# A change to a kernel

A Trainium2 kernel in raw Bass. Each change is traced through the code before it is run; then its result is given, and at the end why.

## The inputs

The reference program's inputs, by name, type and shape:

~~~text
x: float32 [8, 64, 64, 96]
L0_conv_in_proj_w: float32 [384, 96]
L0_conv_conv_w: float32 [192, 1, 3, 3]
L0_conv_conv_b: float32 [192]
L0_conv_x_proj_w: float32 [4, 38, 192]
L0_conv_dt_projs_w: float32 [4, 192, 6]
L0_conv_dt_projs_b: float32 [4, 192]
L0_conv_A_logs: float32 [768, 16]
L0_conv_Ds: float32 [768]
L0_conv_out_norm_w: float32 [192]
L0_conv_out_norm_b: float32 [192]
L0_conv_out_proj_w: float32 [96, 192]
L1_attn_Wqkv: float32 [96, 288]
L1_attn_bqkv: float32 [288]
L1_attn_Wff: float32 [96, 96]
L1_attn_bff: float32 [96]
L1_ffn_W1: float32 [384, 96]
L1_ffn_b1: float32 [384]
L1_ffn_W2: float32 [96, 384]
L1_ffn_b2: float32 [96]
~~~

## The kernel

This version passes the check below. Parts that the changes do not touch are left out, as marked.

~~~python
import concourse.bass as bass
from concourse import mybir
from contextlib import ExitStack
FP32 = mybir.dt.float32
BF16 = mybir.dt.bfloat16
FP16 = mybir.dt.float16
FP8 = mybir.dt.float8e5
ALU = mybir.AluOpType
ACT = mybir.ActivationFunctionType
ds = bass.ds
H = W = 64
L = H * W
C = 96
DI = 192
NSTATE = 16
RANK = 6
NK = 4
HEADS = 6
TILES = 3
SEG = 1024
NSEG = L // SEG
CH = 512
NCH = L // CH
SPLIT = 3
FF = 4 * C
PAD = H + 2
def at(ap, i):
    if isinstance(i, int):
        return ap[:, i]
    rest = "".join(f" d{n}" for n in range(len(ap.shape) - 2))
    if not rest:
        return ap[:, ds(i, 1)]
    names = rest.split()
    return ap[:, ds(i, 1)].rearrange(f"p o{rest} -> p (o {names[0]})" + "".join(" " + n for n in names[1:]))
def memory(nc, ctx):
    def sb(name, shape, dt=FP32):
        return ctx.enter_context(nc.sbuf_tensor(name, shape, dt))
    def ps(name, shape, dt=FP32):
        return ctx.enter_context(nc.psum_tensor(name, shape, dt))
    def sem(name):
        return ctx.enter_context(nc.semaphore(name))
    return sb, ps, sem
def phase1(nc, a, scan_in, gn, NP):
    ctx = ExitStack()
    with ctx:
# ... lines 46 to 87 left out
        NJ = TILES * NCH
        CHAIN = 5
        block = ctx.enter_context(nc.Block())
        @block.sync
        def _(sp):
            for dst, src in ((w_in[:, :, :], a["w_in_x"]), (gmat[:, :], a["gmat"]), (ident[:, :], a["ident"]),
                             (taps[:, :, :], a["taps"]), (cbias[:, :], a["conv_b"])):
                sp.dma_start(dst, src).then_inc(w_loaded, 16)
            sp.sem_inc(stored0, 32)
            sp.sem_inc(stored, 48)
            with sp.Fori(0, NP) as p:
                sp.wait_ge(proj_mm, p * NJ + 1)
                for i in range(2):
                    sp.dma_start(xin[:, i, :], a["xT"][:, ds((p * 2 + i) * L, L)]).then_inc(x_loaded, 16)
                for t in range(TILES):
                    q = p * TILES + t
                    sp.wait_ge(stored0, q * 16 + 32)
                    sp.wait_ge(silu_done, q * NCH + NCH + 4)
                    sp.wait_ge(flip_dve, q * 2 + 2)
                    sp.sem_inc(sp_tick, 1)
                    sp.wait_ge(flip_pool, q + 1)
                    for k in range(NK):
                        src = at(order[0][:, :, :], q % 2) if k == 0 else order[k][:, :]
                        dst = scan_in[ds((p * NK + k) * NSEG, NSEG), :, t, :].rearrange("s p j -> p s j")
                        sp.dma_start(dst, src.rearrange("p (s j) -> p s j", s=NSEG)).then_inc(stored0 if k == 0 else stored, 16)
            sp.wait_ge(pad_zeroed, 2)
            for s in range(2):
                for t in range(TILES):
                    sp.dma_start(scan_in[NP * NK * NSEG + s, :, t, :], zeros[:, :]).then_inc(zero_stored, 16)
            sp.wait_ge(zero_stored, 16 * 2 * TILES)
            sp.wait_ge(stored0, 16 * NP * TILES + 32)
            sp.wait_ge(stored, 48 * (NP * TILES + 1))
        @block.gpsimd
        def _(pool):
            nc.gpsimd.memset(padded[:, :, :, :], 0.0).then_inc(pad_zeroed, 1)
            nc.gpsimd.memset(zeros[:, :], 0.0).then_inc(pad_zeroed, 1)
            with pool.Fori(0, NP * TILES) as q:
                pool.wait_ge(silu_done, q * NCH + NCH + 4)
                pool.wait_ge(stored, q * 48 + 48)
                pool.sem_inc(pool_tick, 1)
                nc.gpsimd.tensor_copy(order[2][:, ::-1], at(order[0][:, :, :], q % 2)).then_inc(flip_pool, 1)
        @block.vector
        def _(dve):
            nc.vector.memset(eps[:, :], 1e-5).then_inc(diag_made, 1)
            dve.wait_ge(w_loaded, 80)
            for c in range(2):
                for tap in range(9):
                    nc.vector.tensor_scalar(diag[:, c, tap, :], ident[:, :], taps[:, c, tap:tap + 1], None,
                                            ALU.mult).then_inc(diag_made, 1)
            dve.sem_inc(proj_mm, 1)
            with dve.Fori(0, NP) as p:
                dve.wait_ge(x_loaded, p * 32 + 32)
                for i in range(2):
                    for c in range(NCH):
                        last = nc.vector.bn_stats(bst[:, i, c, :], xin[:, i, c * CH:(c + 1) * CH])
                last.then_inc(small, 1)
                dve.wait_ge(small, p * CHAIN + 1)
                dve.sem_inc(dve_tick, 1)
                for i in range(2):
                    last = nc.vector.bn_aggr(mv[:, i, :], bst[:, i, :, :].rearrange("p c s -> p (c s)"))
                last.then_inc(small, 1)
                dve.wait_ge(stat_mm, p * 2 + 1)
                nc.vector.tensor_copy(gmean[:, :], pstat[:, 0, :]).then_inc(small, 1)
                dve.wait_ge(small, p * CHAIN + 3)
                nc.vector.tensor_tensor(dev[:, :], mv[:, :, 0], gmean[:, :], ALU.subtract).then_inc(small, 1)
                dve.wait_ge(small, p * CHAIN + 4)
                nc.vector.tensor_tensor(dev[:, :], dev[:, :], dev[:, :], ALU.mult).then_inc(gn_done, 1)
                dve.wait_ge(gn_done, p * 3 + 1)
                nc.vector.tensor_tensor(wvar[:, :], dev[:, :], mv[:, :, 1], ALU.add).then_inc(small, 1)
                dve.wait_ge(sd_done, p + 1)
                nc.vector.reciprocal(gn[:, 0, ds(p * 2, 2)], gsd[:, :]).then_inc(gn_done, 1)
                dve.wait_ge(gn_done, p * 3 + 2)
                nc.vector.scalar_tensor_tensor(gn[:, 1, ds(p * 2, 2)], gmean[:, :], -1.0, gn[:, 0, ds(p * 2, 2)],
                                               ALU.mult, ALU.mult).then_inc(gn_done, 1)
                for t in range(TILES):
                    q = p * TILES + t
                    dve.wait_ge(silu_done, q * NCH + NCH + 4)
                    dve.wait_ge(stored, q * 48 + 48)
                    x0 = at(order[0][:, :, :], q % 2).rearrange("p (h w) -> p w h", h=H)
                    nc.vector.tensor_copy(order[1][:, :].rearrange("p (w h) -> p w h", w=W), x0).then_inc(flip_dve, 1)
                    dve.wait_ge(flip_dve, q * 2 + 1)
                    nc.vector.tensor_copy(order[3][:, :], order[1][:, ::-1]).then_inc(flip_dve, 1)
        @block.scalar
        def _(act):
            act.wait_ge(pad_zeroed, 1)
            act.sem_inc(proj_out, 3)
            act.sem_inc(silu_done, 4)
            with act.Fori(0, NP) as p:
                act.wait_ge(stat_mm, p * 2 + 2)
                act.wait_ge(diag_made, 1)
                nc.scalar.activation(gsd[:, :], pstat[:, 1, :], ACT.Sqrt, bias=eps[:, :]).then_inc(sd_done, 1)
                act.wait_ge(gn_done, p * 3 + 3)
                for i in range(2):
                    nc.scalar.activation(xin[:, i, :], xin[:, i, :], ACT.Identity, bias=gn[:, 1, ds(p * 2 + i, 1)],
                                         scale=gn[:, 0, ds(p * 2 + i, 1)]).then_inc(normed, 1)
                for j in range(NJ):
                    t, c = divmod(j, NCH)
                    act.wait_ge(proj_mm, p * NJ + j + 2)
                    if c == 0:
                        act.wait_ge(conv_mm, p * NJ + NCH * (t + 1))
                    nc.scalar.activation(padded[:, t, 1 + 8 * c:9 + 8 * c, 1:W + 1],
                                         pproj[:, j % 3, :].rearrange("p (h w) -> p h w", w=W),
                                         ACT.Identity).then_inc(proj_out, 1)
                for j in range(NJ):
                    t, c = divmod(j, NCH)
                    act.wait_ge(conv_mm, p * NJ + NJ + j + 1)
                    if c == 0:
                        act.wait_ge(stored0, (p * TILES + t) * 16 + 16)
                    nc.scalar.activation(at(order[0][:, :, :], (p * TILES + t) % 2)[:, c * CH:(c + 1) * CH],
                                         pconv[:, j % 4, :], ACT.Silu,
                                         bias=cbias[:, t // 2:t // 2 + 1]).then_inc(silu_done, 1)
        @block.tensor
        def _(pe):
            pe.wait_ge(w_loaded, 80)
            pe.wait_ge(diag_made, 19)
            pe.sem_inc(conv_mm, NJ)
            with pe.Fori(0, NP) as p:
                pe.wait_ge(small, p * CHAIN + 2)
                nc.tensor.matmul(pstat[:, 0, :], gmat[:, :], mv[:, :, 0], start=True, stop=True).then_inc(stat_mm, 1)
                pe.wait_ge(small, p * CHAIN + 5)
                nc.tensor.matmul(pstat[:, 1, :], gmat[:, :], wvar[:, :], start=True, stop=True).then_inc(stat_mm, 1)
                pe.wait_ge(normed, p * 2 + 2)
                for j in range(NJ):
                    t, c = divmod(j, NCH)
                    pe.wait_ge(proj_out, p * NJ + j + 1)
                    cols = slice(c * CH, (c + 1) * CH)
                    if t < 2:
                        last = nc.tensor.matmul(pproj[:, j % 3, :], w_in[:, 0, :], xin[:, t, cols], start=True, stop=True)
                    else:
                        nc.tensor.matmul(pproj[:, j % 3, :], w_in[:, 1, :], xin[:, 0, cols], start=True, stop=False)
                        last = nc.tensor.matmul(pproj[:, j % 3, :], w_in[:, 2, :], xin[:, 1, cols], start=False, stop=True)
                    last.then_inc(proj_mm, 1)
                for j in range(NJ):
                    t, c = divmod(j, NCH)
                    if c == 0:
                        pe.wait_ge(proj_out, p * NJ + NCH * (t + 1) + 3)
                    pe.wait_ge(silu_done, p * NJ + j + 1)
                    for tap in range(9):
                        dy, dx = divmod(tap, 3)
                        last = nc.tensor.matmul(pconv[:, j % 4, :], diag[:, t // 2, tap, :],
                                                padded[:, t, 8 * c + dy:8 * c + dy + 8, dx:dx + W],
                                                start=(tap == 0), stop=(tap == 8))
                    last.then_inc(conv_mm, 1)
def phase2(nc, a, scan_in, scan_out, NP):
    NS = NP * NK * NSEG
    LEAD = 3
    RING = 4
    FIRST_USES = 2 + TILES + LEAD
    Z_AT = 2
    PROJECT_AT = (4, 6)
    DT_AT = 7
    SPLIT_AT = (11, 13, 15)
    STEP_USES = TILES * (NSTATE + 1) + len(PROJECT_AT)
    HN, HP, HY, HS = 1, 4, 4, 2
    def uses_before(s, t, n, kind, last):
        extra = sum(1 for at_ in PROJECT_AT if at_ < n) if last else 0
        return s * STEP_USES + t * (NSTATE + 1) + (FIRST_USES + n + (n > Z_AT) + extra + (kind != "C"))
    ctx = ExitStack()
    with ctx:
        sb, ps, sem = memory(nc, ctx)
        x = sb("x", [128, 2, TILES, SEG])
        dt = sb("dt", [128, 2 * TILES, SEG])
        dtx = sb("dtx", [128, 2 * TILES, SEG])
        partsB = sb("partsB", [SPLIT * 32, 2, SEG], BF16)
        partsC = sb("partsC", [SPLIT * 32, 2, SEG], BF16)
        xdbl = sb("xdbl", [96, SEG])
        hi = sb("hi", [96, SEG], BF16)
        mid = sb("mid", [96, SEG], BF16)
        lo = sb("lo", [96, SEG], BF16)
        rest = sb("rest", [96, SEG])
        tail = sb("tail", [128, SEG])
        relu = sb("relu", [128, SEG])
        dA = sb("dA", [128, RING, SEG])
        h = sb("h", [128, RING, SEG])
        Cb = sb("Cb", [128, RING, SEG])
        prod = sb("prod", [128, RING, SEG])
        ybuf = sb("ybuf", [128, SEG])
        state = sb("state", [128, TILES * NSTATE])
        sel = sb("sel", [96, TILES, NSTATE, 128], BF16)
        ident = sb("ident", [128, 128])
        wx = sb("wx", [128, TILES, 96])
        wdt = sb("wdt", [2 * RANK, 128])
        bdt = sb("bdt", [128, NK * TILES])
        Aneg = sb("Aneg", [128, NK * TILES * NSTATE])
        bc = ps("bc", [128, 2, SEG])
        shared = ps("shared", [128, SEG])
        ysum = ps("ysum", [128, SEG])
        c_loaded = sem("c_loaded")
        a_ready = sem("a_ready")
        x_loaded = sem("x_loaded")
        wx_loaded = sem("wx_loaded")
        wdt_loaded = sem("wdt_loaded")
        parts_loaded = sem("parts_loaded")
        bc_ready = sem("bc_ready")
        shared_full = sem("shared_full")
        shared_free = sem("shared_free")
        hi_done = sem("hi_done")
        split_done = sem("split_done")
        sp_self = sem("sp_self")
        sp_done = sem("sp_done")
        dt_done = sem("dt_done")
        dtx_done = sem("dtx_done")
        exp_done = sem("exp_done")
        u_done = sem("u_done")
        scan_done = sem("scan_done")
        st_done = sem("st_done")
        p_done = sem("p_done")
        y_done = sem("y_done")
        y_evac = sem("y_evac")
        y_stored = sem("y_stored")
        block = ctx.enter_context(nc.Block())
        @block.sync
        def _(sp):
            for dst, src in ((sel[:, :, :, :], a["sel"]), (ident[:, :], a["ident"]), (bdt[:, :], a["dt_b"]),
                             (Aneg[:, :], a["A_logs"])):
                sp.dma_start(dst, src).then_inc(c_loaded, 16)
            def load_x(s, slot):
                sp.dma_start(at(x[:, :, :, :], slot), scan_in[ds(s, 1), :, :, :].rearrange("o p t j -> p (o t) j")
                             ).then_inc(x_loaded, 16)
            def order_of(s):
                return (s // NSEG) % NK
            def load_wx(s):
                sp.dma_start(wx[:, :, :], a["wx"][ds(order_of(s), 1), :, :, :].rearrange("o p t m -> p (o t) m")
                             ).then_inc(wx_loaded, 16)
            def load_wdt(q):
                sp.dma_start(wdt[:, :], a["wdt"][ds(order_of(q // TILES) * TILES + q % TILES, 1), :, :]
                             .rearrange("o p m -> (o p) m")).then_inc(wdt_loaded, 16)
            def stack_parts(slot):
                for part, src in enumerate((hi, mid, lo)):
                    for dst, row in ((partsB, 32), (partsC, 64)):
                        sp.dma_start(at(dst[32 * part:32 * part + 32, :, :], slot), src[row:row + 32, :]
                                     ).then_inc(parts_loaded, 16)
            load_x(0, 0)
            load_wx(0)
            load_wdt(0)
            sp.sem_inc(y_stored, 32)
            sp.wait_ge(x_loaded, 16)
            load_x(1, 1)
            sp.wait_ge(shared_full, 1)
            load_wx(1)
            sp.wait_ge(split_done, 3)
            stack_parts(0)
            for q in range(TILES):
                sp.wait_ge(shared_full, 2 + q)
                load_wdt(q + 1)
            sp.wait_ge(parts_loaded, 96)
            sp.wait_ge(split_done, 6)
            stack_parts(1)
            with sp.Fori(0, NS) as s:
                sp.wait_ge(dtx_done, s * TILES + TILES)
                sp.wait_ge(shared_full, s * STEP_USES + FIRST_USES)
                sp.wait_ge(x_loaded, s * 16 + 32)
                load_x(s + 2, s % 2)
                load_wx(s + 2)
                with sp.Fori(0, TILES) as t:
                    q = s * TILES + t
                    sp.wait_ge(shared_full, uses_before(s, t, Z_AT, "z", False) + 1)
                    load_wdt(q + 4)
                    sp.wait_ge(y_evac, q + 2)
                    sp.dma_start(scan_out[ds(s, 1), :, ds(t, 1), :].rearrange("o p t j -> (o p) (t j)"), ybuf[:, :]
                                 ).then_inc(y_stored, 16)
                sp.wait_ge(split_done, s * 3 + 9)
                stack_parts(s % 2)
            sp.wait_ge(x_loaded, 16 * (NS + 2))
            sp.wait_ge(wx_loaded, 16 * (NS + 2))
            sp.wait_ge(wdt_loaded, 16 * (NS * TILES + 4))
            sp.wait_ge(parts_loaded, 96 * (NS + 2))
            sp.wait_ge(y_stored, 16 * (NS * TILES + 2))
        @block.tensor
        def _(pe):
            def project(slot, halves=(0, 1)):
                for half in halves:
                    cols = slice(half * CH, half * CH + CH)
                    for t in range(TILES):
                        rhs = at(x[:, :, t, :], slot)[:, cols]
                        last = nc.tensor.matmul(shared[0:96, cols], wx[:, t, :], rhs,
                                                start=(t == 0), stop=(t == TILES - 1))
                last.then_inc(shared_full, 1)
            def spread_dt():
                for half in range(2):
                    cols = slice(half * CH, half * CH + CH)
                    last = nc.tensor.matmul(shared[:, cols], wdt[:, :], xdbl[0:2 * RANK, cols], start=True, stop=True)
                last.then_inc(shared_full, 1)
            def broadcast(parts, out, q, n):
                kind, slot = q % TILES, (q // TILES) % 2
                for half in range(2):
                    cols = slice(half * CH, half * CH + CH)
                    last = nc.tensor.matmul(out[:, cols], at(sel[:, :, n, :], kind), at(parts[:, :, cols], slot),
                                            start=True, stop=True)
                return last
            pe.sem_inc(y_done, HY - 1)
            pe.wait_ge(c_loaded, 64)
            pe.wait_ge(wx_loaded, 16)
            pe.wait_ge(x_loaded, 16)
            project(0)
            for half in range(2):
                nc.tensor.matmul(ysum[:, half * CH:half * CH + CH], ident[:, :],
                                 x[:, 0, 0, half * CH:half * CH + CH], start=True, stop=False)
            for t in range(TILES):
                pe.wait_ge(wdt_loaded, 16 + 16 * t)
                pe.wait_ge(shared_free, 1 + t)
                spread_dt()
            pe.wait_ge(wx_loaded, 32)
            pe.wait_ge(x_loaded, 32)
            pe.wait_ge(shared_free, 1 + TILES)
            project(1)
            pe.wait_ge(parts_loaded, 96)
            for n in range(LEAD):
                pe.wait_ge(shared_free, 2 + TILES + n)
                broadcast(partsC, shared, 0, n).then_inc(shared_full, 1)
                if n >= 2:
                    pe.wait_ge(scan_done, n - 1 + HN)
                broadcast(partsB, bc[:, n % 2, :], 0, n).then_inc(bc_ready, 1)
            def add_product(n):
                for half in range(2):
                    cols = slice(half * CH, half * CH + CH)
                    last = nc.tensor.matmul(ysum[:, cols], ident[:, :], prod[:, n % RING, cols],
                                            start=(n == 0), stop=(n == NSTATE - 1))
                last.then_inc(y_done, 1)
            def tile(s, t, last):
                q = s * TILES + t
                for n in range(NSTATE):
                    ahead = n + LEAD
                    qa, na = (q, ahead) if ahead < NSTATE else (q + 1, ahead - NSTATE)
                    if ahead == NSTATE:
                        pe.wait_ge(parts_loaded, s * 96 + 192)
                    pe.wait_ge(shared_free, uses_before(s, t, n, "C", last))
                    broadcast(partsC, shared, qa, na).then_inc(shared_full, 1)
                    pe.wait_ge(scan_done, q * NSTATE + (n + 2 + HN))
                    broadcast(partsB, bc[:, na % 2, :], qa, na).then_inc(bc_ready, 1)
                    if n == Z_AT:
                        pe.wait_ge(wdt_loaded, q * 16 + 64)
                        pe.wait_ge(shared_free, uses_before(s, t, n, "z", last))
                        spread_dt()
                    if last and n in PROJECT_AT:
                        pe.wait_ge(wx_loaded, s * 16 + 48)
                        pe.wait_ge(x_loaded, s * 16 + 48)
                        pe.wait_ge(shared_free, uses_before(s, t, n, "projection", last))
                        project(s % 2, (PROJECT_AT.index(n),))
                    pe.wait_ge(p_done, q * NSTATE + (n + HP))
                    if n == 1:
                        pe.wait_ge(y_evac, q + 1)
                    add_product((n - 1) % NSTATE)
            with pe.Fori(0, NS) as s:
                with pe.Fori(0, TILES - 1) as t:
                    tile(s, t, False)
                tile(s, TILES - 1, True)
            pe.wait_ge(p_done, NS * TILES * NSTATE + HP)
            add_product(NSTATE - 1)
        @block.scalar
        def _(act):
            nc.scalar.preload_act_table_set("natural_log_exp_and_others")
            act.wait_ge(c_loaded, 64)
            nc.scalar.activation(Aneg[:, :], Aneg[:, :], ACT.Exp).then_inc(a_ready, 1)
            act.wait_ge(a_ready, 1)
            nc.scalar.activation(Aneg[:, :], Aneg[:, :], ACT.Copy, scale=-1.0).then_inc(a_ready, 1)
            act.wait_ge(a_ready, 2)
            act.sem_inc(st_done, HS)
            def take_projection(cols=slice(0, SEG)):
                nc.scalar.activation(xdbl[:, cols], shared[0:96, cols], ACT.Copy).then_inc(shared_free, 1)
            def take_z(q):
                col = ((q // (NSEG * TILES)) % NK) * TILES + q % TILES
                nc.scalar.activation(tail[:, :], shared[:, :], ACT.Abs, bias=bdt[:, ds(col, 1)]).then_inc(sp_self, 1)
                nc.scalar.activation(relu[:, :], shared[:, :], ACT.Relu, bias=bdt[:, ds(col, 1)]).then_inc(shared_free, 1)
            def tail_exp(q):
                act.wait_ge(sp_self, q * 2 + 1)
                nc.scalar.activation(tail[:, :], tail[:, :], ACT.Exp, scale=-1.0).then_inc(sp_self, 1)
            def tail_ln(q):
                act.wait_ge(sp_self, q * 2 + 2)
                nc.scalar.activation(tail[:, :], tail[:, :], ACT.Ln, bias=1.0).then_inc(sp_done, 1)
            def take_y(q):
                act.wait_ge(y_done, q * NSTATE + HY)
                act.wait_ge(y_stored, q * 16 + 16)
                nc.scalar.activation(ybuf[:, :], ysum[:, :], ACT.Copy).then_inc(y_evac, 1)
            def decay(q, n):
                col = ((q // (NSEG * TILES)) % NK) * (TILES * NSTATE) + (q % TILES) * NSTATE + n
                nc.scalar.activation(dA[:, n % RING, :], at(dt[:, :, :], q % (2 * TILES)),
                                     ACT.Exp, scale=Aneg[:, ds(col, 1)]).then_inc(exp_done, 1)
            def take_c(n):
                nc.scalar.activation(Cb[:, n % RING, :], shared[:, :], ACT.Copy).then_inc(shared_free, 1)
            act.wait_ge(shared_full, 1)
            take_projection()
            act.wait_ge(shared_free, 1)
            nc.scalar.activation(hi[:, :], xdbl[:, :], ACT.Copy).then_inc(hi_done, 1)
            for q in range(TILES):
                act.wait_ge(shared_full, 2 + q)
                if q:
                    act.wait_ge(dt_done, q)
                take_z(q)
                tail_exp(q)
                tail_ln(q)
            act.wait_ge(shared_full, 2 + TILES)
            act.wait_ge(split_done, 3)
            take_projection()
            act.wait_ge(shared_free, 2 + TILES)
            act.wait_ge(parts_loaded, 96)
            nc.scalar.activation(hi[:, :], xdbl[:, :], ACT.Copy).then_inc(hi_done, 1)
            act.wait_ge(dt_done, 1)
            for n in range(LEAD):
                decay(0, n)
                act.wait_ge(shared_full, 3 + TILES + n)
                take_c(n)
            def tile(s, t, last):
                q = s * TILES + t
                for n in range(NSTATE):
                    ahead = n + LEAD
                    qa, na = (q, ahead) if ahead < NSTATE else (q + 1, ahead - NSTATE)
                    if ahead == NSTATE:
                        act.wait_ge(dt_done, q + 2)
                    act.wait_ge(scan_done, q * NSTATE + (n + HN))
                    decay(qa, na)
                    if n == 1:
                        take_y(q)
                    if n - 1 == Z_AT:
                        act.wait_ge(shared_full, uses_before(s, t, n - 1, "z", last) + 1)
                        act.wait_ge(dt_done, q + TILES)
                        take_z(q + TILES)
                    if last and n - 1 in PROJECT_AT:
                        half = PROJECT_AT.index(n - 1)
                        act.wait_ge(shared_full, uses_before(s, t, n - 1, "projection", last) + 1)
                        act.wait_ge(split_done, s * 3 + 6)
                        take_projection(slice(half * CH, half * CH + CH))
                    act.wait_ge(shared_full, uses_before(s, t, n, "C", last) + 1)
                    act.wait_ge(p_done, q * NSTATE + (n + HP))
                    take_c(na)
                    if n % 2:
                        act.wait_ge(scan_done, q * NSTATE + (n + 1 + HN))
                        nc.scalar.activation(
                            state[:, ds(t * NSTATE + (n - 1), 2)],
                            h[:, (n - 1) % RING:(n - 1) % RING + 2, SEG - 1:SEG].rearrange("p n o -> p (n o)"),
                            ACT.Copy).then_inc(st_done, 1)
                    if n == Z_AT + 2:
                        tail_exp(q + TILES)
                    if n == Z_AT + 4:
                        tail_ln(q + TILES)
                    if last and n == PROJECT_AT[1] + 1:
                        act.wait_ge(shared_free, uses_before(s, t, n, "C", last))
                        act.wait_ge(parts_loaded, s * 96 + 192)
                        nc.scalar.activation(hi[:, :], xdbl[:, :], ACT.Copy).then_inc(hi_done, 1)
            with act.Fori(0, NS) as s:
                with act.Fori(0, TILES - 1) as t:
                    tile(s, t, False)
                tile(s, TILES - 1, True)
            take_y(NS * TILES)
        @block.vector
        def _(dve):
            dve.sem_inc(scan_done, HN)
            def tile(q, t, first_segment):
                dve.wait_ge(dtx_done, q + 1)
                for n in range(NSTATE):
                    dve.wait_ge(bc_ready, q * NSTATE + (n + 1))
                    nc.vector.tensor_tensor(bc[:, n % 2, :], bc[:, n % 2, :], at(dtx[:, :, :], q % (2 * TILES)),
                                            ALU.mult).then_inc(u_done, 1)
                    dve.wait_ge(exp_done, q * NSTATE + (n + 1))
                    dve.wait_ge(p_done, q * NSTATE + (n - 3 + HP))
                    dve.wait_ge(st_done, q * (NSTATE // 2) + (n // 2 - 1 + HS))
                    dve.wait_ge(u_done, q * NSTATE + (n + 1))
                    nc.vector.tensor_tensor_scan(h[:, n % RING, :], dA[:, n % RING, :], bc[:, n % 2, :],
                                                 0.0 if first_segment else state[:, ds(t * NSTATE + n, 1)],
                                                 ALU.mult, ALU.add).then_inc(scan_done, 1)
            with dve.Fori(0, NP * NK) as order:
                with dve.Fori(0, TILES) as t:
                    tile(order * (NSEG * TILES) + t, t, True)
                with dve.Fori(1, NSEG) as seg:
                    with dve.Fori(0, TILES) as t:
                        tile((order * NSEG + seg) * TILES + t, t, False)
            dve.wait_ge(p_done, NS * TILES * NSTATE + HP)
            dve.wait_ge(st_done, NS * TILES * NSTATE // 2 + HS)
            dve.sem_inc(scan_done, 1)
        @block.gpsimd
        def _(pool):
            nc.gpsimd.memset(prod[:, RING - 1, :], 0.0).then_inc(p_done, HP)
            def split(step, parts=3):
                if parts in (0, 3):
                    nc.gpsimd.tensor_tensor(mid[:, :], xdbl[:, :], hi[:, :], ALU.subtract).then_inc(split_done, 1)
                if parts in (1, 3):
                    nc.gpsimd.tensor_tensor(rest[:, :], xdbl[:, :], hi[:, :], ALU.subtract).then_inc(split_done, 1)
                if parts in (2, 3):
                    pool.wait_ge(split_done, step * 3 + 2)
                    nc.gpsimd.tensor_tensor(lo[:, :], rest[:, :], mid[:, :], ALU.subtract).then_inc(split_done, 1)
            def make_dt(q):
                nc.gpsimd.tensor_tensor(at(dt[:, :, :], q % (2 * TILES)), tail[:, :], relu[:, :], ALU.add
                                        ).then_inc(dt_done, 1)
            def make_dtx(q, xs, xt):
                pool.wait_ge(dt_done, q + 1)
                nc.gpsimd.tensor_tensor(at(dtx[:, :, :], q % (2 * TILES)), at(dt[:, :, :], q % (2 * TILES)),
                                        at(x[:, :, :, :].rearrange("p s t j -> p (s t) j"), xs * TILES + xt),
                                        ALU.mult).then_inc(dtx_done, 1)
            pool.wait_ge(hi_done, 1)
            split(0)
            for q in range(TILES):
                pool.wait_ge(sp_done, q + 1)
                make_dt(q)
                make_dtx(q, 0, q)
            pool.wait_ge(parts_loaded, 96)
            pool.wait_ge(hi_done, 2)
            split(1)
            def tile(s, t, last):
                q = s * TILES + t
                for n in range(NSTATE):
                    pool.wait_ge(exp_done, q * NSTATE + (n + 2))
                    pool.wait_ge(y_done, q * NSTATE + (n - 3 + HY))
                    pool.wait_ge(scan_done, q * NSTATE + (n + 1 + HN))
                    nc.gpsimd.tensor_tensor(prod[:, n % RING, :], h[:, n % RING, :], Cb[:, n % RING, :],
                                            ALU.mult).then_inc(p_done, 1)
                    if n == DT_AT:
                        pool.wait_ge(sp_done, q + (TILES + 1))
                        make_dt(q + TILES)
                    if n == DT_AT + 2:
                        pool.wait_ge(x_loaded, s * 16 + 32)
                        make_dtx(q + TILES, (s + 1) % 2, t)
                    if last and n in SPLIT_AT:
                        part = SPLIT_AT.index(n)
                        if part == 0:
                            pool.wait_ge(parts_loaded, s * 96 + 192)
                            pool.wait_ge(hi_done, s + 3)
                        split(s + 2, part)
            with pool.Fori(0, NS) as s:
                with pool.Fori(0, TILES - 1) as t:
                    tile(s, t, False)
                tile(s, TILES - 1, True)
def phase3(nc, a, scan_in, scan_out, x1T, gn, NP):
    ctx = ExitStack()
    with ctx:
        sb, ps, sem = memory(nc, ctx)
        y = [sb(f"p3_y{k}", [128, L]) for k in range(NK)]
        xc = sb("p3_xc", [128, L])
        acc = sb("p3_acc", [128, TILES, L])
        x = sb("p3_x", [C, 2, L])
        Ds = sb("p3_Ds", [128, TILES, NK])
        Dsum = sb("p3_Dsum", [128, TILES])
        w_z = sb("p3_w_z", [C, 3, 128])
        wo = sb("p3_wo", [128, TILES, C])
        norm = sb("p3_norm", [128, 2, TILES])
        meanw = sb("p3_meanw", [128, TILES, 2])
        spread = sb("p3_spread", [2, TILES, 128])
        eps = sb("p3_eps", [2, 1])
        mrow = sb("p3_mrow", [2, CH])
        sdrow = sb("p3_sdrow", [2, CH])
        rrow = sb("p3_rrow", [2, CH])
        d = sb("p3_d", [128, TILES, CH])
        sq = sb("p3_sq", [128, TILES, CH])
        gate = sb("p3_gate", [128, TILES, CH])
        xn = sb("p3_xn", [C, 2, CH])
        xo = sb("p3_xo", [C, 2, CH])
        pwide = ps("p3_pwide", [128, TILES, CH])
        pz = ps("p3_pz", [128, 2, CH])
        pout = ps("p3_pout", [C, 2, CH])
        prow = ps("p3_prow", [2, CH])
        w_loaded = sem("p3_w_loaded")
        y_loaded = sem("p3_y_loaded")
        x_loaded = sem("p3_x_loaded")
        setup = sem("p3_setup")
        pair_sum = sem("p3_pair_sum")
        pe_tick = sem("p3_pe_tick")
        acc_step = sem("p3_acc_step")
        x_used = sem("p3_x_used")
        row_mm = sem("p3_row_mm")
        wide_mm = sem("p3_wide_mm")
        z_mm = sem("p3_z_mm")
        out_mm = sem("p3_out_mm")
        mrow_done = sem("p3_mrow_done")
        d_done = sem("p3_d_done")
        sq_done = sem("p3_sq_done")
        sd_done = sem("p3_sd_done")
        r_done = sem("p3_r_done")
        dn_done = sem("p3_dn_done")
        aff_done = sem("p3_aff_done")
        xn_done = sem("p3_xn_done")
        silu_done = sem("p3_silu_done")
        g_done = sem("p3_g_done")
        xo_done = sem("p3_xo_done")
        stored = sem("p3_stored")
        block = ctx.enter_context(nc.Block())
        cols = lambda c: ds(c * CH, CH)
        @block.sync
        def _(sp):
            for dst, src in ((Ds[:, :, :], a["Ds"]), (w_z[:, :, :], a["w_in_z"]), (wo[:, :, :], a["wo"]),
                             (norm[:, :, :], a["norm"]), (meanw[:, :, :], a["meanw"]), (spread[:, :, :], a["spread"])):
                sp.dma_start(dst, src).then_inc(w_loaded, 16)
            sp.sem_inc(stored, 16)
            with sp.Fori(0, NP) as p:
                sp.wait_ge(xo_done, p * NCH + 1)
                for i in range(2):
                    sp.dma_start(x[:, i, :], a["xT"][:, ds((p * 2 + i) * L, L)]).then_inc(x_loaded, 16)
                for t in range(TILES):
                    sp.wait_ge(acc_step, (p * TILES + t) * 3 + 1)
                    for dst, src in ((xc, (scan_in, 0)), (y[0], (scan_out, 0)), (y[3], (scan_out, 3)),
                                     (y[1], (scan_out, 1)), (y[2], (scan_out, 2))):
                        from_ = src[0][ds((p * NK + src[1]) * NSEG, NSEG), :, t, :].rearrange("s p j -> p s j")
                        sp.dma_start(dst[:, :].rearrange("p (s j) -> p s j", s=NSEG), from_).then_inc(y_loaded, 16)
                with sp.Fori(0, NCH) as c:
                    sp.wait_ge(xo_done, p * NCH + c + 2)
                    for i in range(2):
                        sp.dma_start(x1T[:, ds((p * 2 + i) * L + c * CH, CH)], xo[:, i, :]).then_inc(stored, 16)
            sp.wait_ge(stored, 32 * NP * NCH + 16)
        @block.gpsimd
        def _(pool):
            with pool.Fori(0, NP) as p:
                with pool.Fori(0, TILES) as t:
                    q = p * TILES + t
                    pool.wait_ge(y_loaded, q * 80 + 80)
                    nc.gpsimd.tensor_tensor(y[1][:, :], y[1][:, :], y[3][:, ::-1], ALU.add).then_inc(pair_sum, 1)
                with pool.Fori(0, NCH) as c:
                    g = p * NCH + c
                    pool.wait_ge(aff_done, g * TILES + TILES)
                    pool.wait_ge(silu_done, g * TILES + TILES)
                    nc.gpsimd.tensor_tensor(gate[:, :, :], gate[:, :, :], sq[:, :, :], ALU.mult).then_inc(g_done, 1)
        @block.vector
        def _(dve):
            nc.vector.memset(eps[:, :], 1e-5).then_inc(setup, 1)
            dve.wait_ge(w_loaded, 96)
            nc.vector.tensor_reduce(Dsum[:, :], Ds[:, :, :], mybir.AxisListType.X, ALU.add).then_inc(setup, 1)
# ... lines 701 to 731 left out
        def _(act):
            act.wait_ge(setup, 1)
            with act.Fori(0, NP) as p:
                act.wait_ge(x_loaded, p * 32 + 32)
                with act.Fori(0, NCH) as c:
                    g = p * NCH + c
                    for i in range(2):
                        nc.scalar.activation(xn[:, i, :], x[:, i, cols(c)], ACT.Identity, bias=gn[:, 1, ds(p * 2 + i, 1)],
                                             scale=gn[:, 0, ds(p * 2 + i, 1)]).then_inc(xn_done, 1)
                    act.wait_ge(row_mm, g * 2 + 1)
                    nc.scalar.activation(mrow[:, :], prow[:, :], ACT.Copy).then_inc(mrow_done, 1)
                    act.wait_ge(d_done, g + 1)
                    nc.scalar.activation(sq[:, :, :], d[:, :, :], ACT.Square).then_inc(sq_done, 1)
                    act.wait_ge(row_mm, g * 2 + 2)
                    nc.scalar.activation(sdrow[:, :], prow[:, :], ACT.Sqrt, bias=eps[:, :]).then_inc(sd_done, 1)
                    for t in range(TILES):
                        act.wait_ge(z_mm, g * TILES + (t + 1))
                        nc.scalar.activation(gate[:, t, :], pz[:, t % 2, :], ACT.Silu).then_inc(silu_done, 1)
                    act.wait_ge(dn_done, g + 1)
                    for t in range(TILES):
                        nc.scalar.activation(sq[:, t, :], d[:, t, :], ACT.Identity, bias=norm[:, 1, t:t + 1],
                                             scale=norm[:, 0, t:t + 1]).then_inc(aff_done, 1)
# ... lines 754 to 788 left out
def phase4(nc, a, x1T, gram, rstd, NG):
    PERI = NCH
# ... lines 791 to 814 left out
        def _(sp):
            sp.dma_start(ident[:, :], a["ident"]).then_inc(w_loaded, 16)
            sp.sem_inc(x_loaded, 16)
            with sp.Fori(0, NG) as g:
                sp.wait_ge(tok_mm, g + 1)
                sp.wait_ge(x_loaded, g * 16 + 16)
                sp.dma_start(at(xt[:, :, :], g % 2), x1T[:, ds(g * CH, CH)]).then_inc(x_loaded, 16)
            sp.wait_ge(x_loaded, 16 * (NG + 1))
        @block.vector
        def _(dve):
            nc.vector.memset(eps[:, :], 1e-5).then_inc(setup, 1)
            nc.vector.memset(xh[:, :, :, C:C + 1], 1.0).then_inc(setup, 1)
            dve.sem_inc(xh_done, 2)
            with dve.Fori(0, NG) as g:
                dve.wait_ge(tok_mm, g + 3)
                tok = at(ptok[:, :, 0:4 * C], g % 2).rearrange("p (j c) -> p j c", j=4)
                for j in range(4):
                    last = nc.vector.bn_stats(bst[:, j, :], tok[:, j, :])
                last.then_inc(chain, 1)
                dve.wait_ge(chain, g * 3 + 1)
                dve.sem_inc(dve_tick, 1)
                for j in range(4):
                    last = nc.vector.bn_aggr(mv[:, j, :], bst[:, j, :])
                last.then_inc(chain, 1)
                dve.wait_ge(sd_done, g + 1)
                nc.vector.reciprocal(at(rstd[:, :, :], g), sd[:, :]).then_inc(chain, 1)
                dve.wait_ge(chain, g * 3 + 3)
                dve.wait_ge(gram_mm, g + 1)
                for j in range(4):
                    last = nc.vector.tensor_scalar(at(xh[:, :, j, 0:C], g % 2), tok[:, j, :], mv[:, j, 0:1],
                                                   rstd[:, ds(g, 1), j], ALU.subtract, ALU.mult)
                last.then_inc(xh_done, 1)
        @block.scalar
        def _(act):
            act.wait_ge(setup, 1)
            act.sem_inc(gram_out, 1)
            with act.Fori(0, NG // PERI) as b:
                with act.Fori(0, PERI) as c:
                    g = b * PERI + c
                    act.wait_ge(chain, g * 3 + 2)
                    nc.scalar.activation(sd[:, :], mv[:, :, 1], ACT.Sqrt, bias=eps[:, :]).then_inc(sd_done, 1)
                act.wait_ge(gram_mm, b * PERI + PERI + 2)
                nc.scalar.activation(at(gram[:, :, :], b), pgram[:, 0:C + 1], ACT.Copy).then_inc(gram_out, 1)
        @block.tensor
        def _(pe):
            pe.wait_ge(w_loaded, 16)
            pe.wait_ge(setup, 2)
            pe.sem_inc(tok_mm, 2)
            pe.sem_inc(gram_mm, 2)
            def transpose(c):
                for j in range(4):
                    last = nc.tensor.transpose(ptok[:, c % 2, j * C:(j + 1) * C], xt[:, c % 2, j::4], ident[0:C, 0:C])
                last.then_inc(tok_mm, 1)
            def add_gram(c):
                for j in range(4):
                    block_j = xh[:, c % 2, j, :]
                    last = nc.tensor.matmul(pgram[:, 0:C + 1], block_j, block_j, start=(c == 0 and j == 0),
                                            stop=(c == PERI - 1 and j == 3))
                last.then_inc(gram_mm, 1)
            with pe.Fori(0, NG // PERI) as b:
                pe.wait_ge(gram_out, b + 1)
                for c in range(PERI):
                    g = b * PERI + c
                    pe.wait_ge(x_loaded, g * 16 + 32)
                    pe.wait_ge(xh_done, g + 1)
                    transpose(c)
                    if c:
                        pe.wait_ge(xh_done, g + 2)
                        add_gram(c - 1)
                pe.wait_ge(xh_done, b * PERI + (PERI + 2))
                add_gram(PERI - 1)
# ... lines 886 to 908 left out
        def _(sp):
            for dst, src in ((ident[:, :], a["ident"]), (wq[:, :], a["wq"]), (wk[:, :], a["wk"]), (wv[:, :], a["wv"]),
                             (wff[:, :], a["wff"]), (bff[C:C + 1, :], a["bff"]), (heads[:, :], a["heads"]),
                             (center[:, :], a["center"])):
                sp.dma_start(dst, src).then_inc(w_loaded, 16)
            sp.wait_ge(w_loaded, 128)
        @block.vector
        def _(dve):
            dve.wait_ge(w_loaded, 128)
            nc.vector.memset(att[:, :, :], 0.0).then_inc(setup, 1)
            dve.wait_ge(setup, 1)
            for b in range(NB):
                last = nc.vector.tensor_copy(att[0:C, b, 0:C], ident[0:C, 0:C])
            last.then_inc(setup, 1)
            with dve.Fori(0, NB) as b:
                dve.wait_ge(setup, b + 2)
                nc.vector.tensor_copy(one[:, :], at(gram[:, :, :], b)).then_inc(taken, 1)
                dve.wait_ge(mm, b * 5 + 1)
                nc.vector.tensor_copy(work[:, 0, :], pw[:, 0:C]).then_inc(out, 1)
                dve.wait_ge(mm, b * 5 + 2)
                nc.vector.tensor_tensor(work[0:C, 1, :], heads[:, :], pw[0:C, 0:C], ALU.mult).then_inc(out, 1)
                dve.wait_ge(mm, b * 5 + 3)
                nc.vector.tensor_copy(work[0:C, 2, :], pw[0:C, 0:C]).then_inc(out, 1)
                dve.wait_ge(mm, b * 5 + 4)
                nc.vector.tensor_copy(work[:, 3, :], pw[:, 0:C]).then_inc(out, 1)
                dve.wait_ge(out, b * 5 + 4)
                nc.vector.tensor_tensor(at(att[C:C + 1, :, 0:C], b), work[C:C + 1, 3, :], bff[C:C + 1, :], ALU.add
                                        ).then_inc(row_out, 1)
                dve.wait_ge(mm, b * 5 + 5)
                nc.vector.tensor_copy(at(att[0:C, :, C:2 * C], b), pw[0:C, 0:C]).then_inc(out, 1)
                dve.sem_inc(setup, 1)
        @block.tensor
        def _(pe):
            pe.wait_ge(w_loaded, 128)
            with pe.Fori(0, NB) as b:
                pe.wait_ge(taken, b + 1)
                nc.tensor.matmul(pw[:, 0:C], one[:, :], wk[:, :], start=True, stop=True).then_inc(mm, 1)
                pe.wait_ge(out, b * 5 + 1)
                nc.tensor.matmul(pw[0:C, 0:C], wv[:, :], work[:, 0, :], start=True, stop=True).then_inc(mm, 1)
                pe.wait_ge(out, b * 5 + 2)
                nc.tensor.matmul(pw[0:C, 0:C], work[0:C, 1, :], wff[:, :], start=True, stop=True).then_inc(mm, 1)
                pe.wait_ge(out, b * 5 + 3)
                nc.tensor.matmul(pw[:, 0:C], wq[:, :], work[0:C, 2, :], start=True, stop=True).then_inc(mm, 1)
                pe.wait_ge(out, b * 5 + 4)
                nc.tensor.matmul(pw[0:C, 0:C], center[:, :], work[0:C, 3, :], start=True, stop=True).then_inc(mm, 1)
                pe.wait_ge(out, b * 5 + 5)
# ... lines 955 to 1015 left out
        def _(sp):
            for dst, src in ((ident[:, :], a["ident"]), (w1[:, :], a["w1"]), (w2[:, :, :], a["w2"]), (b1[:, :], a["b1"]),
                             (b2[:, :], a["b2"].to_broadcast([128, C]))):
                sp.dma_start(dst, src).then_inc(w_loaded, 16)
            def load(g, slot):
                sp.dma_start(xt[0:C, slot, :], x1T[:, ds(g * CH, CH)]).then_inc(x_loaded, 16)
            sp.wait_ge(setup, 1)
            sp.sem_inc(stored, 32)
            load(0, 0)
            sp.wait_ge(x_loaded, 16)
            load(1, 1)
            with sp.Fori(0, NG // 2) as i:
                for u in range(2):
                    g = i * 2 + u
                    sp.wait_ge(att_mm, g + 1)
                    sp.wait_ge(x_loaded, g * 16 + 32)
                    load((g + 2) % NG, u)
                    sp.wait_ge(res_done, g + 2)
                    sp.wait_ge(stored, g * 16 + 32)
                    sp.dma_start(tokens[ds(g, 1), :, :, :].rearrange("o p j c -> (o p) j c"), res[:, u, :, :]
                                 ).then_inc(stored, 16)
            sp.wait_ge(x_loaded, 16 * (NG + 2))
            sp.wait_ge(stored, 16 * (NG + 2))
        @block.gpsimd
        def _(pool):
            pool.wait_ge(setup, 10)
            pool.sem_inc(ob_done, 1)
            pool.sem_inc(res_done, 1)
            with pool.Fori(0, NG // 2) as i:
                for u in range(2):
                    g = i * 2 + u
                    pool.wait_ge(res_done, g + 1)
                    pool.wait_ge(o_done, g + 2)
                    nc.gpsimd.tensor_tensor(ob16[:, :, :], o16[:, :, :], b2q[:, :, :], ALU.add).then_inc(ob_done, 1)
                    pool.wait_ge(stored, g * 16 + 16)
                    pool.wait_ge(ob_done, g + 2)
                    nc.gpsimd.tensor_tensor(res[:, u, :, :], ob16[:, :, :], at(t2[:, :, :, :], g % 4), ALU.add
                                            ).then_inc(res_done, 1)
# ... lines 1054 to 1121 left out
            def deviation(g):
                act.wait_ge(chain, g * 3 + 2)
                nc.scalar.activation(sd[:, :], mv[:, :, 1], ACT.Sqrt, bias=eps[:, :]).then_inc(sd_done, 1)
# ... lines 1125 to 1199 left out
def build(nc, a, out):
    B = out.shape[0]
    NP = B // 2
    NS = NP * NK * NSEG
    NG = B * NCH
    scan_in = nc.dram_tensor("scan_in", [NS + 2, 128, TILES, SEG], FP32).ap()
    scan_out = nc.dram_tensor("scan_out", [NS, 128, TILES, SEG], FP32).ap()
    x1T = nc.dram_tensor("x1T", [C, B * L], FP32).ap()
    keep = ExitStack()
    with keep:
        gn = keep.enter_context(nc.sbuf_tensor("gn", [C, 2, B], FP32))
# ... lines 1211 to 1213 left out
        gram = keep.enter_context(nc.sbuf_tensor("gram", [C + 1, B, C + 1], FP32))
        rstd = keep.enter_context(nc.sbuf_tensor("rstd", [128, NG, 4], FP32))
        att = keep.enter_context(nc.sbuf_tensor("att", [C + 1, B, 2 * C], FP32))
# ... lines 1217 to 1219 left out
def kernel(**inputs):
# ... lines 1221 to 1225 left out
    B = f["x"].shape[0]
    f32 = np.float32
    def halves(w):
        z = np.zeros_like(w)
        return np.concatenate([w, z], -1), np.concatenate([z, w], -1)
    def tile_rows(w):
        return np.stack([w[:128], w[:128], np.concatenate([w[128:], w[128:]], 0)], 1)
    def in_proj(w):
        return np.stack([w[:128].T, *halves(w[128:].T)], 1)
    lay = {}
    lay["xT"] = f["x"].reshape(B * L, C).T
# ... lines 1237 to 1286 left out
    for name, v in lay.items():
        arrays[f"in_{name}"] = np.ascontiguousarray(v)
        aps[name] = nc.dram_tensor(f"in_{name}", v.shape, mybir.dt.from_np(v.dtype), kind="ExternalInput").ap()
    out = nc.dram_tensor("out_0", (B, H, W, C), FP32, kind="ExternalOutput").ap()
    build(nc, aps, out)
    r = run_bass_kernel_spmd(nc, [arrays], core_ids=[0])
    return r.results[0]["out_0"]
~~~

## The check

Each version is built for the chip and then run in the instruction-level simulator with its race detector on. The run must end, and the outputs must be finite and agree with the reference within bounds. A version can fail by a data race, a semaphore race, a deadlock, NaN or inf, wrong values, a read of memory that it has not written, or a refusal by the build. The simulator fills memory that was never written with NaN and refuses most reads of bytes that still belong to an earlier tile. The race detector takes semaphore waits and drains, with what follows from them, as order. Queue order serves between TensorE's matmuls and transposes, except in the row-tile case below; on another engine it does not order a compute instruction's write after an earlier compute instruction's read, whatever the distance. It also counts as data races, when nothing orders them, two engines on one PSUM bank and 32-partition quadrant, reads included; two matmuls from different row tiles of one tiling mode into one bank and quadrant; and two Pool instructions in which different Q7 cores both read or both write the same 16 partitions, the cores being counted from each operand's start partition. A wait on an engine's compute instruction covers its earlier compute instructions. Most reads of SBUF or PSUM bytes last written under another tensor's name are refused, padding included.

## Change 1, to the kernel above

~~~diff
--- before.py
+++ after.py
@@ -231,14 +231,17 @@
 def phase2(nc, a, scan_in, scan_out, NP):
     NS = NP * NK * NSEG
     LEAD = 3
+    LEAD_C = 4
     RING = 4
-    FIRST_USES = 2 + TILES + LEAD
+    FIRST_USES = 2 + TILES + LEAD_C
     Z_AT = 2
     PROJECT_AT = (4, 6)
     DT_AT = 7
     SPLIT_AT = (11, 13, 15)
     STEP_USES = TILES * (NSTATE + 1) + len(PROJECT_AT)
     HN, HP, HY, HS = 1, 4, 4, 2
+    def unit(q, n):
+        return (q, n) if n < NSTATE else (q + 1, n - NSTATE)
     def uses_before(s, t, n, kind, last):
         extra = sum(1 for at_ in PROJECT_AT if at_ < n) if last else 0
         return s * STEP_USES + t * (NSTATE + 1) + (FIRST_USES + n + (n > Z_AT) + extra + (kind != "C"))
@@ -392,9 +395,11 @@
             pe.wait_ge(shared_free, 1 + TILES)
             project(1)
             pe.wait_ge(parts_loaded, 96)
-            for n in range(LEAD):
+            for n in range(LEAD_C):
                 pe.wait_ge(shared_free, 2 + TILES + n)
                 broadcast(partsC, shared, 0, n).then_inc(shared_full, 1)
+                if n == LEAD:
+                    break
                 if n >= 2:
                     pe.wait_ge(scan_done, n - 1 + HN)
                 broadcast(partsB, bc[:, n % 2, :], 0, n).then_inc(bc_ready, 1)
@@ -407,14 +412,16 @@
             def tile(s, t, last):
                 q = s * TILES + t
                 for n in range(NSTATE):
-                    ahead = n + LEAD
-                    qa, na = (q, ahead) if ahead < NSTATE else (q + 1, ahead - NSTATE)
-                    if ahead == NSTATE:
+                    pe.wait_ge(scan_done, q * NSTATE + (n + 2 + HN))
+                    broadcast(partsB, bc[:, (n + LEAD) % 2, :], *unit(q, n + LEAD)).then_inc(bc_ready, 1)
+                    if n + LEAD_C == NSTATE:
                         pe.wait_ge(parts_loaded, s * 96 + 192)
                     pe.wait_ge(shared_free, uses_before(s, t, n, "C", last))
-                    broadcast(partsC, shared, qa, na).then_inc(shared_full, 1)
-                    pe.wait_ge(scan_done, q * NSTATE + (n + 2 + HN))
-                    broadcast(partsB, bc[:, na % 2, :], qa, na).then_inc(bc_ready, 1)
+                    broadcast(partsC, shared, *unit(q, n + LEAD_C)).then_inc(shared_full, 1)
+                    pe.wait_ge(p_done, q * NSTATE + (n + HP))
+                    if n == 1:
+                        pe.wait_ge(y_evac, q + 1)
+                    add_product((n - 1) % NSTATE)
                     if n == Z_AT:
                         pe.wait_ge(wdt_loaded, q * 16 + 64)
                         pe.wait_ge(shared_free, uses_before(s, t, n, "z", last))
@@ -424,10 +431,6 @@
                         pe.wait_ge(x_loaded, s * 16 + 48)
                         pe.wait_ge(shared_free, uses_before(s, t, n, "projection", last))
                         project(s % 2, (PROJECT_AT.index(n),))
-                    pe.wait_ge(p_done, q * NSTATE + (n + HP))
-                    if n == 1:
-                        pe.wait_ge(y_evac, q + 1)
-                    add_product((n - 1) % NSTATE)
             with pe.Fori(0, NS) as s:
                 with pe.Fori(0, TILES - 1) as t:
                     tile(s, t, False)
@@ -483,19 +486,18 @@
             act.wait_ge(parts_loaded, 96)
             nc.scalar.activation(hi[:, :], xdbl[:, :], ACT.Copy).then_inc(hi_done, 1)
             act.wait_ge(dt_done, 1)
-            for n in range(LEAD):
-                decay(0, n)
+            for n in range(LEAD_C):
                 act.wait_ge(shared_full, 3 + TILES + n)
                 take_c(n)
+                if n < LEAD:
+                    decay(0, n)
             def tile(s, t, last):
                 q = s * TILES + t
                 for n in range(NSTATE):
-                    ahead = n + LEAD
-                    qa, na = (q, ahead) if ahead < NSTATE else (q + 1, ahead - NSTATE)
-                    if ahead == NSTATE:
+                    if n + LEAD == NSTATE:
                         act.wait_ge(dt_done, q + 2)
                     act.wait_ge(scan_done, q * NSTATE + (n + HN))
-                    decay(qa, na)
+                    decay(*unit(q, n + LEAD))
                     if n == 1:
                         take_y(q)
                     if n - 1 == Z_AT:
@@ -508,8 +510,8 @@
                         act.wait_ge(split_done, s * 3 + 6)
                         take_projection(slice(half * CH, half * CH + CH))
                     act.wait_ge(shared_full, uses_before(s, t, n, "C", last) + 1)
-                    act.wait_ge(p_done, q * NSTATE + (n + HP))
-                    take_c(na)
+                    act.wait_ge(p_done, q * NSTATE + (n + 1 + HP))
+                    take_c(unit(q, n + LEAD_C)[1])
                     if n % 2:
                         act.wait_ge(scan_done, q * NSTATE + (n + 1 + HN))
                         nc.scalar.activation(
@@ -585,7 +587,6 @@
             def tile(s, t, last):
                 q = s * TILES + t
                 for n in range(NSTATE):
-                    pool.wait_ge(exp_done, q * NSTATE + (n + 2))
                     pool.wait_ge(y_done, q * NSTATE + (n - 3 + HY))
                     pool.wait_ge(scan_done, q * NSTATE + (n + 1 + HN))
                     nc.gpsimd.tensor_tensor(prod[:, n % RING, :], h[:, n % RING, :], Cb[:, n % RING, :],
~~~

### Trace

1. The hunks, in diff order.
 - Constants: `LEAD_C = 4` is added. `FIRST_USES` goes from 8 to 9. A helper `unit` wraps indices into the next tile. Touches every wait on `shared_full` and `shared_free`.
 - PE prologue: four C broadcasts into `shared`, three B broadcasts into `bc`.
 - PE `tile`: order becomes B (n+3), C (n+4), `add_product`, z, projection. The `parts_loaded` wait moves to n=12. The second removed block is the old place of `add_product` with its waits.
 - ACT prologue: `take_c(n)` now precedes `decay(0, n)`, with a fourth `take_c`.
 - ACT `tile`: `decay` uses `unit`. `take_c` fills `Cb` for n+4 and waits on `p_done` one higher.
 - Pool `tile`: the `exp_done` wait before each product is removed.

2. Do the counts for `shared` still agree? Prologue uses are project(0) 1, `spread_dt` 3, project(1) 1, and C 0..3, which make 4: nine in all. `uses_before(0, 0, 0, "C", False)` gives 9. At n=2, C waits for 11 and z for 12. At n=3, C waits for 13, and iterations 0..2 added three C and one z to nine. A step holds 3*17+2=53 uses, equal to `STEP_USES`. SP's wait `s * STEP_USES + FIRST_USES` is 9 at s=0, met by the prologue, and 62 at s=1, met at the end of step 0. The counts agree.

3. Can `take_c` overwrite a `Cb` slot still being read? At iteration n it writes slot (n+4)%4 = n%4, which product n reads. It waits `act.wait_ge(p_done, q * NSTATE + (n + 1 + HP))`. With `HP` = 4 set by the memset, at q=0, n=0 that is 5, so product 0 has finished. At n=15 it is 20, so product 15 has finished. The raised wait closes the overwrite.

4. Is `Cb` filled before Pool reads it, with `exp_done` no longer waited on? Product n waits for scan n through `scan_done` at `q * NSTATE + (n + 1 + HN)`. Scan n follows DVE's `dve.wait_ge(exp_done, q * NSTATE + (n + 1))`, so decay n has finished. ACT issues `take_c(0), decay 0, take_c(1), decay 1, take_c(2), decay 2, take_c(3)`, then decay 3, `take_c(4)`, and so on. Decay n always follows `take_c(n)`, and under the check a wait on a compute instruction covers earlier compute instructions on that engine. For n=3, `take_c(3)` is in the prologue and decay 3 in iteration 0. The order reaches Pool through DVE.

5. What else did the removed Pool wait protect? `make_dt` writes the `dt` slot last read by decays of tile q-3, which scans of that tile already cover. `tail` and `relu` are covered by `sp_done`, and `xdbl` by `hi_done`. Nothing there is left open.

6. PSUM and parts. B n+3 goes to `bc[(n+3)%2]`, the slot of unit n+1, after `scan_done` at n+2+HN, so scan n+1 has finished reading it. C n+4 waits for the previous `shared` use to be taken. The C read of the next step's parts now begins at n=12, and `if n + LEAD_C == NSTATE` puts the parts wait there; B crosses at n=13, later. `add_product(0)` still waits `y_evac` at n=1. These are ordered.

7. Does the new PE order stall in a middle trip? Take n=8 of a tile. B 11 needs scan 9. Scan 9 needs `bc_ready` 9 (PE iteration 6), decay 9 (ACT iteration 6), product 5, and state copies through pair 2, that is ACT iteration 5. None is at or beyond iteration 8. C 12 needs `take_c(11)` at ACT iteration 7, which needs product 7. Product 7 needs scan 7 and the add of PE iteration 4. z at n=2 needs `take_c(6)`, hence product 2, hence scan 2, whose B was issued in the prologue for the first tile and in PE iteration 15 of the tile before for a later one. The middle trips advance.

8. Does the last trip advance? Let Q = NS*TILES and take the last tile, q = Q-1, n = 15. PE first executes `pe.wait_ge(scan_done, q * NSTATE + (n + 2 + HN))`, which is (Q-1)*16+17+1 = 16Q+2. DVE supplies `HN` = 1 plus 16Q scans, so 16Q+1. The missing one is only the closing `dve.sem_inc(scan_done, 1)`.

9. What precedes that closing increment? DVE waits `p_done` at `NS * TILES * NSTATE + HP`, and `st_done` at `NS * TILES * NSTATE // 2 + HS` = 8Q+2. ACT makes 8 state copies per tile, beginning from `HS` = 2, so the value 8Q+2 needs the very last copy, at n=15 of the last tile.

10. What precedes that last copy on ACT? In iteration 15 ACT runs `act.wait_ge(shared_full, uses_before(s, t, n, "C", last) + 1)`, then the `p_done` wait, `take_c`, and after them `if n % 2:` with the copy into `state`. With s = NS-1, t = 2, n = 15, the threshold is (NS-1)*53 + 34 + 9 + 15 + 1 + 2 + 1 = 53*NS + 9. The total of `shared_full` is nine from the prologue plus 53 per step: the same 53*NS + 9. So this wait needs the very last C broadcast, the one of PE iteration 15.

11. Where is that broadcast? In the changed PE loop, `broadcast(partsC, shared, *unit(q, n + LEAD_C)).then_inc(shared_full, 1)` comes after the B wait of step 8 in program order. The wait stands on the PE queue ahead of it, so it cannot issue first. The cycle: PE waits for DVE's closing increment, DVE for ACT's last state copy, ACT for the C broadcast behind PE's wait.

12. Is there an escape? In the original order C stood before the `scan_done` wait, so ACT could finish its copy and release DVE. No other line increments `scan_done`: the initial `dve.sem_inc(scan_done, HN)`, the scans and the closing increment are all. `st_done` is incremented by ACT alone. Product 15 itself completes, since it needs scan 15 and an add from PE iteration 12; the `p_done` side is satisfied and `st_done` is what fails. The cycle does not depend on timing.

13. Remaining places. Operands keep the shapes and memories they had, and no buffer grows. SP's final waits on stores would also hang behind the missing last evacuation, as `take_y(NS * TILES)` follows the stuck ACT iteration.

14. Weighing: the accesses examined in steps 3 to 6 are ordered, so no race is expected earlier. The certain fault is the three-engine cycle at the last iteration of `phase2`. The forecast is a deadlock among PE, ACT and DVE.

Verdict before the run: it deadlocks (chance of passing: 3 in 100).

### Result

The version deadlocked.

~~~text
DeadlockException: Deadlock detected!
simulate(): machine quiescent with 9 timeline(s) still parked — deadlock:
  Core 0: PE waits for DVE, DVE waits for ACT, ACT waits for PE.
  The program has branches, so an instruction said to be still to come may never run.
  Core 0: PE is stuck at I-2203 (Matmult, kernel.py:378): scan_done (Sem138) is 3073 and must be >= 3074. DVE I-3539 (EventSemaphore) would add 1, but DVE is stuck at it.
  Core 0: DVE is stuck at I-3539 (EventSemaphore): st_done (Sem139) is 1537 and must be >= 1538. ACT I-2366 (Activation, kernel.py:517) adds 1 on each pass of its loop, and ACT is stuck in that loop at I-3038; 15 more instructions would add to it.
  Core 0: ACT is stuck at I-3038 (RegisterAlu, just before kernel.py:470): shared_full (Sem128) is 3400 and must be >= 3401. PE I-1552 (Matmult, kernel.py:378) adds 1 on each pass of its loop, and PE is stuck in that loop at I-2203; 35 more instructions would add to it.
  Core 0: PL is stuck at I-3862 (EventSemaphore): barrier_Pool_Activation_PE_DVE_SP_gather (Sem96) is 0 and must be >= 4. SP I-3859 (Drain, just before kernel.py:668) would add 1, but comes 22 instructions after I-5569, where SP is stuck; 19 more instructions would add to it.
  Core 0: SP is stuck at I-5569 (FusedRegOps, just before kernel.py:350): y_evac (Sem142) is 192 and must be >= 193. ACT I-2349 (Activation, kernel.py:464) adds 1 on each pass of its loop, and ACT is stuck in that loop at
~~~

## Trying a fix

Steps 8 to 11 found this cycle: with Q = 192, PE lacks `scan_done` 3074, DVE `st_done` 1538, ACT `shared_full` 3401. The repair must free DVE's closing increment from ACT's last copy; dropping that `st_done` wait keeps the changed B-before-C order.

~~~diff
--- before.py
+++ after.py
@@ -555,5 +555,4 @@
                         tile((order * NSEG + seg) * TILES + t, t, False)
             dve.wait_ge(p_done, NS * TILES * NSTATE + HP)
-            dve.wait_ge(st_done, NS * TILES * NSTATE // 2 + HS)
             dve.sem_inc(scan_done, 1)
         @block.gpsimd
~~~

Product 15 needs no last C broadcast, so the `p_done` wait passes, DVE increments, PE issues B and C, and ACT finishes. The risk is a semaphore race: ACT's waits may no longer precede the increment. Yet the last product follows every scan, so the increment comes after all that those waits counted, which is safe. The final B writes a slot whose scan has ended. A data race hidden by the deadlock is the remaining doubt. Chance of passing: 88 in 100.

The patched version passed the check.

The run confirms that without the `st_done` wait the program ends with right values and no reported race; on a chip the patched version was not run. This cures the fault and keeps all of change 1. It gives up DVE's own order behind ACT's last two state copies. Lowering that wait by one, to the copy before the last, is another place where the code allows a mend; no run tested it. The try says too much in "must": issuing C ahead of PE's `scan_done` wait, as before the change, would break the cycle as well, but gives up the new order (not run).

## Why change 1 failed

An engine stops at an unmet wait, so a closing increment may not wait on work that stands behind the wait it serves. The rule comes from the code and the message. Before the change PE issued the last C broadcast ahead of its `scan_done` wait, and that alone made DVE's wait safe. The debugging page of the Trainium skill lists unsatisfiable semaphore waits as a cause of hangs, so a chip would hang too (not run).

The trace in hindsight. The forecast was right, and steps 8 to 11 decided it. Step 12's claim that the `p_done` side is satisfied is borne out, since DVE stands at the `st_done` wait that follows it.

Step 13 is false in "SP's final waits on stores would also hang": SP never gets there. It stops inside its loop at `sp.wait_ge(y_evac, q + 2)`, needing 193 and holding 192. Its stated cause, the missing last `take_y(NS * TILES)`, is right. Step 1 says too much in "every wait": the new constant reaches the waits built from `FIRST_USES`, while prologue waits such as `pe.wait_ge(shared_free, 1 + t)` keep their values; the count of step 2 does not rest on it.

The pass of the patched version supports the closures of steps 3 to 6 in the simulator.

To carry over. When a change moves an instruction that another engine waits for behind a semaphore wait on its own engine, find which increment meets that wait, in the last trip too, where it may be a closing one, and whether the engine giving it waits, directly or through others, for the moved instruction.
